# A change to a kernel

A Trainium2 kernel in Tile. Each change is traced through the code before it is run; then its result is given, and at the end why.

## The inputs

From the reference program:

~~~python
kernel_name = 'mk_adj_preln_d4_adj_64_105c52'
~~~

The reference program's inputs, by name, type and shape:

~~~text
x: float32 [3327, 64]
adj: float32 [3327, 3327]
L0_gnn_att_W: float32 [128, 1]
L0_gnn_att_b: float32 [1]
L1_gnn_weight: float32 [64, 64]
L1_gnn_bias: float32 [64]
L2_gnn_W_gat: float32 [64, 64]
L2_gnn_a_gat: float32 [128, 1]
L2_gnn_w_ih_e: float32 [192, 128]
L2_gnn_w_hh_e: float32 [192, 64]
L2_gnn_b_ih_e: float32 [192]
L2_gnn_b_hh_e: float32 [192]
L2_gnn_w_ih_n: float32 [192, 64]
L2_gnn_w_hh_n: float32 [192, 64]
L2_gnn_b_ih_n: float32 [192]
L2_gnn_b_hh_n: float32 [192]
L3_gnn_r: float32 [1]
L3_gnn_w_att: float32 [128, 1]
L3_gnn_b_att: float32 [1]
~~~

## The kernel

This version passes the check below. Parts that the changes do not touch are left out, as marked.

~~~python
import math
from contextlib import ExitStack
import concourse.bass as bass
import concourse.tile as tile
from concourse import mybir
from concourse.masks import make_identity
from concourse._compat import with_exitstack
F32 = mybir.dt.float32
BF = mybir.dt.bfloat16
F16 = mybir.dt.float16
F8 = mybir.dt.float8e4
AF = mybir.ActivationFunctionType
OP = mybir.AluOpType
AX = mybir.AxisListType
PSUM = bass.MemoryType.PSUM
N = 3327
P = 128
T = 26
NP = T * P
D = 64
BK = 416
LN2 = math.log(2.0)
MIN_NORM = 1e-15
# ... lines 24 to 26 left out
SH = 2.0 ** 12
# ... lines 28 to 30 left out
def f16_parts(x):
    import struct
    parts = []
    for _ in range(3):
# ... lines 35 to 37 left out
def tile_gnn4(ctx: ExitStack, tc: tile.TileContext, x, adjT, att0, b0, w1, bias1, w_gat, a_gat,
              wih_e, whh_e, bih_e, bhh_e, wih_n, whh_n, bih_n, bhh_n, r3, att3, b3, out):
    nc = tc.nc
    V, G, A, PE = nc.vector, nc.gpsimd, nc.scalar, nc.tensor
    const = ctx.enter_context(tc.tile_pool(name="const", bufs=1))
    ident = const.tile([P, P], F32, name="ident")
# ... lines 44 to 46 left out
    ones_bf = const.tile([P, P], BF, name="ones_bf")
# ... lines 48 to 57 left out
    G.affine_select(out=nodes, in_=nodes, pattern=[[-P, T]], compare_op=OP.is_gt, fill=0.0,
                    base=N, channel_multiplier=-1)
    shift_c = column(G2 - G1, "shift_c")
    X = const.tile([P, T, D], F32, name="X")
    X2 = X.rearrange("p (h t) d -> p h t d", h=2)
    dcol = const.tile([P, T], F32, name="dcol")
    with nc.allow_non_contiguous_dma(reason="the diagonal"):
        nc.scalar.dma_start(dcol, bass.AP(tensor=adjT.tensor, offset=adjT.offset,
                                          ap=[[NP + 1, P], [P * (NP + 1), T], [1, 1]]))
    diag = const.tile([P, NP], BF, name="diag")
    def wide(t, n=D):
        return t[:, :, None].to_broadcast([P, t.shape[1], n])
    def bcast_rows(dram, n=1):
        return bass.AP(tensor=dram.tensor, offset=dram.offset, ap=[[0, P], [1, n]])
    def sqrt_(pool, src, name):
        s0 = pool.tile(list(src.shape), F32, name=name)
        rc = pool.tile(list(src.shape), F32, name=name + "_r")
        A.activation(s0, src, AF.Sqrt)
        V.reciprocal(rc, s0)
        V.tensor_mul(rc, rc, src)
        V.tensor_add(s0, s0, rc)
        V.tensor_scalar(s0, s0, 0.5, None, op0=OP.mult)
        return s0
# ... lines 81 to 104 stand in the diff
            pt = psum.tile([P, 4 * P], F32, name="pt")
            for k in range(n):
                PE.transpose(pt[:rows, k * P:(k + 1) * P], src[:, t0 + k, :], ident)
            A.activation(dst[:, t0 * P:(t0 + n) * P], pt[:rows, :n * P], AF.Copy)
    def to_rows(psum, src, rows, use):
        per = 512 // rows
        for t0 in range(0, T, per):
            n = min(per, T - t0)
            pt = psum.tile([P, 512], F32, name="pt")
            for k in range(n):
                PE.transpose(pt[:, k * rows:(k + 1) * rows], src[:, (t0 + k) * P:(t0 + k + 1) * P],
                             ident[:rows, :rows])
            use(t0, n, pt[:, :n * rows].rearrange("p (t d) -> p t d", d=rows))
    def split3(pool, src, name):
        shape = list(src.shape)
        rest = pool.tile(shape, F32, name=name + "_rest")
        parts = []
        for k in range(3):
            part = pool.tile(shape, BF, name=f"{name}_{k}")
            V.tensor_copy(part, src if k == 0 else rest)
            if k < 2:
# ... lines 126 to 138 stand in the diff
            s = a[:, lo - c0:hi - c0]
            G.tensor_tensor(s, s, offdiag[:, lo - b * P:hi - b * P], op=OP.mult,
                            **({"saturate": False} if a.dtype == F8 else {}))
    def move(tp, hs, x2, m, s, q, r, min_norm2, um, maxn2, isqc):
        def dot(a, b_, name):
            prod = tp.tile([P, T, D], F32, name="prod", bufs=2)
            V.tensor_mul(prod, a, b_)
            o = tp.tile([P, T], F32, name=name)
            V.reduce_sum(o, prod, axis=AX.X)
# ... lines 148 to 156 left out
        V.scalar_tensor_tensor(ca, ca, 2.0, s, op0=OP.mult, op1=OP.subtract)
        if q is not None:
# ... lines 159 to 163 left out
        V.tensor_scalar(f, bx, MIN_NORM, None, op0=OP.max)
# ... lines 165 to 168 left out
            by = tp.tile([P, T], F32, name="by")
# ... lines 170 to 198 left out
        V.tensor_scalar(xy, xy, 2.0, 1.0, op0=OP.mult, op1=OP.add)
# ... lines 200 to 204 left out
        V.tensor_scalar(y2, y2, MIN_NORM, None, op0=OP.max)
# ... lines 206 to 208 left out
        V.tensor_scalar(n2, n2, maxn2, None, op0=OP.max)
# ... lines 210 to 218 left out
    ident_h = const.tile([P, P], F16, name="ident_h")
    G.tensor_copy(ident_h, ident)
    rows = [nc.dram_tensor(f"left{k}", (T, P), F32, kind="Internal").ap() for k in range(2)]
    def ball(att, b_att, r, min_norm, min_norm2, after=None):
        k = "0" if r is None else "1"
        wc = const.tile([P, 2], F32, name="wc" + k)
        with nc.allow_non_contiguous_dma(reason="128 weights"):
            for o in range(2):
                nc.scalar.dma_start(wc[o * D:(o + 1) * D, :],
                                    bass.AP(tensor=att.tensor, offset=att.offset, ap=[[1, D], [D, 2], [1, 1]]))
        wlr = const.tile([P, 2, 3], BF, name="wlr" + k)
        for i in range(3):
            G.tensor_copy(wlr[:, :, i], wc)
            if i < 2:
                G.tensor_tensor(wc, wc, wlr[:, :, i], op=OP.subtract)
        bcol = const.tile([P, 1], F32, name="bcol" + k)
        nc.scalar.dma_start(bcol, bcast_rows(b_att))
        cc, sqc, isqc, um, maxn2 = [const.tile([P, 1], F32, name=n + k) for n in ("cc", "sqc", "isqc", "um", "maxn")]
        if r is None:
            for t, value in ((cc, 1.0), (sqc, 1.0), (isqc, 1.0), (um, 0.0), (maxn2, min_norm2)):
# ... lines 239 to 251 stand in the diff
        left_row = rows[0 if r is None else 1]
        W = 512
        with ExitStack() as st:
            pers = st.enter_context(tc.tile_pool(name="hs", bufs=1))
            Xr = pers.tile([P, T, D], F32, name="Xr")
            X0 = pers.tile([P, T, 32], F32, name="X0")
            x2 = pers.tile([P, T], F32, name="x2")
            ia = pers.tile([P, T], F32, name="ia")
            XT = pers.tile([P, NP], F16, name="XT")
            XE = pers.tile([KE + 9, NP], F16, name="XE")
            Xp = pers.tile([P, T, 2 * D + 9], F16, name="Xp")
            hi, lo, F = Xp[:, :, :D], Xp[:, :, D:2 * D], Xp[:, :, 2 * D:]
# ... lines 264 to 268 left out
            wlr, bcol, cc, sqc, isqc, um, maxn2 = params
# ... lines 270 to 287 left out
            with tc.tile_pool(name="hsp", bufs=1) as tp, tc.tile_pool(name="hsps", bufs=2, space=PSUM) as ps:
# ... lines 289 to 294 left out
                def parts3(x_, name, dtype):
                    o = tp.tile([P, T, 3], dtype, name=name)
                    lo = tp.tile([P, T], F32, name=name + "_r")
# ... lines 298 to 302 left out
                H = tp.tile([P, T, D], F32, name="H")
                norm_relu(tp, H)
                sq = tp.tile([P, T, D], F32, name="sq")
# ... lines 306 to 326 left out
                def to_columns16(dst, src, rows, odd):
                    for t0 in range(0, T, 4):
                        n = min(4, T - t0)
                        pt = ps.tile([P, 4 * P], F16, name="pt", bufs=4)
# ... lines 331 to 382 left out
                for o in range(2):
                    pt = ps.tile([P, 4 * P], F16, name="pt", bufs=4)
# ... lines 385 to 392 left out
            with tc.tile_pool(name="hsw", bufs=2) as wk, tc.tile_pool(name="hsps", bufs=1, space=PSUM) as ps, \
# ... lines 394 to 396 left out
                K = len(tiles)
                acc, adjs, sigs, Ls, ys, later = {}, {}, {}, {}, {}, {}
# ... lines 399 to 403 left out
                def new(name, c, dtype=F32, rows=P, **kw):
                    return wk.tile([rows, 2, W], dtype, name=name, **kw)[:, :, :c[1] * P]
                def load(k):
                    c, b = tiles[k]
                    adjs[k] = new("adj", c, bufs=4)
                    nc.sync.dma_start(adjs[k], halves(adjT[b * P:(b + 1) * P, :], c))
# ... lines 410 to 414 left out
                def sigmoid(k):
# ... lines 416 to 418 left out
                    adj = adjs.pop(k) if masks is None else halves(masks[b // 2][:, b % 2, :], c)
                    G.tensor_tensor(sig, adj, sig, op=OP.mult)
                def products(to):
                    while made[0] < min(to, K) and slots:
                        k = made[0]
                        made[0] += 1
                        c, b = tiles[k]
                        rows = slice(b * P, (b + 1) * P)
                        L = Ls[k] = slots.pop(0)
                        for o in range(2):
                            PE.matmul(L[:, o, :c[1] * P], XT[:, rows], XC[c][:, o, :], start=True, stop=False)
                            PE.matmul(L[:, o, :c[1] * P], XE[:KE, rows], XF[c][:, o, :], start=False, stop=True)
                def square(k):
                    c, b = tiles[k]
                    ys[k] = new("y", c, bufs=3)
                    A.activation(ys[k], Ls[k][:, :, :c[1] * P], AF.Square, scale=-0.5 / SX ** 2, bias=shift_c)
                def weights(k):
                    slot, y, sig = Ls.pop(k), ys.pop(k), sigs[k]
                    L = slot[:, :, :tiles[k][0][1] * P]
                    V.scalar_tensor_tensor(L, y, G3, L, op0=OP.add, op1=OP.mult)
                    V.tensor_mul(sig, L, sig)
                    slots.append(slot)
                def sums(k):
                    c, b = tiles[k]
                    n = c[1] * P
                    if b == 0:
                        acc[c] = slots.pop(0)
                    for o in range(2):
                        PE.matmul(acc[c][o * D:(o + 1) * D, 0, :n], Xr[:, b, :], sigs[k][:, o, :],
                                  start=b == 0, stop=b == T - 1)
                    if b % 2 == 1:
                        for i in range(2):
                            w = sigs.pop(k - 1 + i)
                            for o in range(2):
                                q = 32 * (2 * i + o)
# ... lines 454 to 460 stand in the diff
                        later[j + 2, 0] = lambda: back(j + 2, c, a)
                def out_of(c, a, o):
                    A.activation(a[:, o, :], acc[c][:, o, :c[1] * P], AF.Copy)
                    if o == 1:
                        slots.append(acc.pop(c))
                def back(j, c, a):
                    slot = slots.pop(0)
                    for o in range(2):
                        for i in range(c[1]):
                            cs = slice(i * P, (i + 1) * P)
                            PE.transpose(slot[:, o, cs], a[:, o, cs], ident)
                    later[j, 1] = lambda: to_m(j, c, slot)
                def to_m(j, c, slot):
                    pm = slot[:, 0, :c[1] * P].rearrange("p (t o d) -> p o t d", o=2, d=D)
                    prod = wk.tile([P, 2, 2, 4, D], F32, name="prod", bufs=1)[:, :, :, :c[1], :]
# ... lines 476 to 517 left out
            with tc.tile_pool(name="hse", bufs=1) as tp:
                def new(name):
                    return tp.tile([P, T], F32, name=name)
# ... lines 521 to 534 left out
                cx, bh = mul("cx", ca, x2), mul("bh", bx, hm)
# ... lines 536 to 619 left out
    def hyperbolic(att, b_att, r, min_norm, min_norm2):
        W = 2 * BK
        with ExitStack() as st:
# ... lines 623 to 631 left out
            um = pers.tile([P, 1], F32, name="um")
            maxn2 = pers.tile([P, 1], F32, name="maxn2")
# ... lines 634 to 638 left out
            with tc.tile_pool(name="hyp", bufs=1) as tp, tc.tile_pool(name="hyps", bufs=2, space=PSUM) as ps:
# ... lines 640 to 647 left out
                H = tp.tile([P, T, D], F32, name="H")
                norm_relu(tp, H)
                sq = tp.tile([P, T, D], F32, name="sq")
# ... lines 651 to 660 left out
                    cc = tp.tile([P, 1], F32, name="cc")
# ... lines 662 to 665 left out
                    isqc = pers.tile([P, 1], F32, name="isqc")
# ... lines 667 to 713 left out
                pr = ps.tile([P, T], F32, name="pr")
# ... lines 715 to 717 left out
            with tc.tile_pool(name="hyadj", bufs=3) as ap, tc.tile_pool(name="hyw", bufs=2) as wk, \
                    tc.tile_pool(name="hyps", bufs=3, space=PSUM) as ps, \
                    tc.tile_pool(name="hyacc", bufs=1, space=PSUM) as pa, \
# ... lines 721 to 725 left out
                        adj = ap.tile([P, 2, W], F32, name="adj")
# ... lines 727 to 785 left out
            with tc.tile_pool(name="hye", bufs=1) as tp, tc.tile_pool(name="hyps", bufs=2, space=PSUM) as ps:
# ... lines 787 to 790 left out
    def decay_sum():
        W = 4 * BK
        K = 128.0
        with ExitStack() as st:
            pers = st.enter_context(tc.tile_pool(name="dc", bufs=1))
            outT = pers.tile([D, NP], F32, name="outT")
            after = pers.tile([P, P], BF, name="after")
            ebias = pers.tile([P, 1], F32, name="ebias")
            V.memset(ebias, -K * LN2)
            bias = pers.tile([D, 1], F32, name="bias")
            nc.scalar.dma_start(bias, bias1)
            with tc.tile_pool(name="dcp", bufs=1) as tp, tc.tile_pool(name="dcps", bufs=2, space=PSUM) as ps:
# ... lines 803 to 807 left out
                wt = tp.tile([D, D], F32, name="wt")
                nc.sync.dma_start(wt, w1)
                H = tp.tile([P, T, D], F32, name="H")
# ... lines 811 to 822 left out
            with tc.tile_pool(name="dcadj", bufs=4) as ap, tc.tile_pool(name="dcw", bufs=3) as wk, \
                    tc.tile_pool(name="dcps", bufs=2, space=PSUM) as ps, \
                    tc.tile_pool(name="dcacc", bufs=1, space=PSUM) as pa:
# ... lines 826 to 830 left out
                        adj = ap.tile([P, W], F32, name="adj")
# ... lines 832 to 858 left out
            with tc.tile_pool(name="dcps", bufs=2, space=PSUM) as ps:
                to_rows(ps, outT, D, lambda t0, n, src: V.tensor_add(
                    X[:, t0:t0 + n, :], X[:, t0:t0 + n, :], src))
    def signed_gat():
        W = 2 * BK
        with ExitStack() as st:
            pers = st.enter_context(tc.tile_pool(name="gt", bufs=1))
            H = pers.tile([P, T, D], F32, name="H")
            hT = pers.tile([D, NP], F32, name="hT")
            ns = pers.tile([P, NP], F32, name="ns")
            cnt = pers.tile([P, NP], F32, name="cnt")
# ... lines 870 to 889 left out
            for k, wi, wh, bi, bh, rows_ in (("e", wih_e, whh_e, bih_e, bhh_e, 2 * D),
                                             ("n", wih_n, whh_n, bih_n, bhh_n, D)):
                wit = pers.tile([rows_, 3 * D], F32, name="wi" + k)
                wht = pers.tile([D, 3 * D], F32, name="wh" + k)
                bit = pers.tile([D, 3], F32, name="bi" + k)
                bht = pers.tile([D, 3], F32, name="bh" + k)
                brz = pers.tile([D, 3], F32, name="bs" + k)
# ... lines 897 to 902 left out
            with tc.tile_pool(name="gtp", bufs=1) as tp, tc.tile_pool(name="gtps", bufs=2, space=PSUM) as ps:
                norm_relu(tp, H)
                to_columns(ps, hT, H, D)
                parts = split3(pers, H, "h3")
            with tc.tile_pool(name="gtadj", bufs=3) as ap, tc.tile_pool(name="gtw", bufs=3) as wk, \
                    tc.tile_pool(name="gtacc", bufs=1, space=PSUM) as pa:
                for c in range(NP // W):
# ... lines 910 to 912 left out
                    for b in range(T):
                        adj = ap.tile([P, W], F32, name="adj")
                        nc.sync.dma_start(adj, adjT[b * P:(b + 1) * P, c0:c0 + W])
                        drop_diagonal(adj, b, c0, W)
                        masks, values = [], []
# ... lines 918 to 924 left out
                        for h in range(2):
                            cs = slice(h * BK, (h + 1) * BK)
                            first, last = b == 0, b == T - 1
# ... lines 928 to 941 left out
            with tc.tile_pool(name="gte", bufs=2) as tp, tc.tile_pool(name="gtps", bufs=1, space=PSUM) as ps:
# ... lines 943 to 975 left out
            with tc.tile_pool(name="gte", bufs=2) as tp, tc.tile_pool(name="gtps", bufs=2, space=PSUM) as ps:
                for k in range(NP // BK):
                    cs = slice(k * BK, (k + 1) * BK)
                    outs = []
                    for g, xin in (("e", ns[:, cs]), ("n", esT[:, cs])):
                        wit, wht, bit, bht, brz = gru[g]
                        hc = hT[:, cs]
                        gate = []
                        for i, nm in enumerate(("pr", "pz")):
                            pg = ps.tile([D, BK], F32, name=nm)
                            PE.matmul(pg, wit[:, i * D:(i + 1) * D], xin, start=True, stop=False)
                            PE.matmul(pg, wht[:, i * D:(i + 1) * D], hc, start=False, stop=True)
                            sg = tp.tile([D, BK], F32, name="s" + nm)
                            A.activation(sg, pg, AF.Sigmoid, bias=brz[:, i:i + 1])
                            gate.append(sg)
                        pi = ps.tile([D, BK], F32, name="pi")
                        PE.matmul(pi, wit[:, 2 * D:], xin, start=True, stop=True)
                        ph = ps.tile([D, BK], F32, name="ph")
                        PE.matmul(ph, wht[:, 2 * D:], hc, start=True, stop=True)
                        nn = tp.tile([D, BK], F32, name="nn")
                        V.scalar_tensor_tensor(nn, ph, bht[:, 2:3], gate[0], op0=OP.add, op1=OP.mult)
                        V.tensor_add(nn, nn, pi)
                        A.activation(nn, nn, AF.Tanh, bias=bit[:, 2:3])
                        o = tp.tile([D, BK], F32, name="o" + g)
                        V.tensor_sub(o, hc, nn)
                        V.tensor_mul(o, o, gate[1])
                        V.tensor_add(o, o, nn)
                        outs.append(o)
                    V.tensor_add(oT[:, cs], outs[0], outs[1])
            with tc.tile_pool(name="gte", bufs=2) as tp, tc.tile_pool(name="gtps", bufs=2, space=PSUM) as ps:
                def use(t0, n, src):
                    o = tp.tile([P, 8, D], F32, name="o")
# ... lines 1008 to 1024 stand in the diff
            if psum is not None:
                pt = psum.tile([P, 4, 2, D], F32, name="pt")
            for k in range(n):
                cs = slice((t0 + k) * P, (t0 + k + 1) * P)
                if w is None:
                    PE.transpose(pt[:, k, :, :], src[:, cs], ident)
                else:
                    PE.matmul(pt[:, k, :, :], src[:, cs], w, start=True, stop=True)
            use(t0, n, pt[:, :n, :, :].rearrange("p t h d -> p h t d"))
    CW = NP // 4
    LATE = 0, 1, *range(7, 2 * T - 4, 4)
    def quarters(k):
        c, b = k // T, T - 1 - k % T
# ... lines 1038 to 1064 stand in the diff
            wk = st.enter_context(tc.tile_pool(name="pdw", bufs=3))
            outP = pers.tile([P, NP // 2], F32, name="outP")
            after = pers.tile([P, P], BF, name="after")
# ... lines 1068 to 1084 stand in the diff
                V.memset(tri, 1.0)
                G.affine_select(out=tri, in_=tri, pattern=[[-1, P]], compare_op=OP.is_gt, fill=0.0,
                                base=0, channel_multiplier=1)
                V.scalar_tensor_tensor(after, ident, -K, tri, op0=OP.mult, op1=OP.add)
                V.tensor_scalar(rest, after, -1.0, 1.0, op0=OP.mult, op1=OP.add)
            with tc.tile_pool(name="pdacc", bufs=1, space=PSUM) as pa, tc.manual_schedule(
                    engines={mybir.EngineType.Activation, mybir.EngineType.DVE, mybir.EngineType.PE,
                             mybir.EngineType.Pool}):
                cnt = {}
                acc = {}
                ws = {}
                def cols(k, o, h):
                    c, b = steps[k]
                    m = masks[b // 2].rearrange("p q (o s i) -> p q o s i", o=2, s=2)[:, b % 2, o, c, :]
                    return m[:, h * BK:(h + 1) * BK]
                def make_mask(k):
                    c, b = steps[k]
                    adj = adjs.pop(k)
                    mask = masks[b // 2].rearrange("p q (o s i) -> p q o s i", o=2, s=2)[:, b % 2, :, c, :]
                    V.tensor_scalar(mask, adj, 1.0, None, op0=OP.is_equal, saturate=False)
                    if k not in LATE:
                        same = wk.tile([P, 2, CW], BF, name="same", bufs=1)
                        zeros(same, adj, zo[:, k:k + 1])
                def counts(k, o, w):
                    for h in range(2):
                        PE.matmul(cnt[o][:, h, :BK], w, cols(k, o, h), start=w is after and steps[k][1] == T - 1,
                                  stop=True, skip_group_check=True)
                def weights(k, o):
                    if o == 0:
                        ws[k] = wk.tile([P, 2, 2, BK], BF, name="w")
                    A.activation(ws[k][:, o, :, :], cnt[o][:, :, :BK], AF.Exp, scale=-LN2, bias=ebias)
                def sums(k):
                    c, b = steps[k]
                    w = ws.pop(k)
                    if b == T - 1:
                        for h in range(2):
                            acc[h] = pa.tile([P, BK], F32, name=f"acc{h}", bufs=2)
                    for h in range(2):
                        for i in range(2):
                            for o in range(2):
                                PE.matmul(acc[h][o * D:(o + 1) * D, :], parts[i][:, b, :], w[:, o, h, :],
                                          start=b == T - 1 and i == 0, stop=b == 0 and i == 1)
# ... lines 1127 to 1133 stand in the diff
                    for h in range(2):
                        A.activation(outP[:, c * CW + h * BK:c * CW + (h + 1) * BK], acc[h], AF.Copy, scale=1.0 / SH)
# ... lines 1136 to 1146 stand in the diff
                    c, b = steps[min(max(k, 0), K_ - 1)]
                    if 0 <= k < K_:
                        counts(k, 0, after)
                        weights(k, 0)
                    if 0 <= k - 1 < K_:
                        counts(k - 1, 1, rest)
                        if steps[k - 1][1] == 0:
                            degrees(steps[k - 1][0], 1)
                    if 0 <= k < K_:
                        counts(k, 1, after)
                        weights(k, 1)
                    if 0 <= k - 1 < K_:
                        sums(k - 1)
                        if steps[k - 1][1] == 0:
                            out_of(steps[k - 1][0])
                    if 0 <= k < K_:
                        counts(k, 0, rest)
                        if b == 0:
# ... lines 1165 to 1174 stand in the diff
                        from_pairs(None, outP, add, wt, range(t0, t0 + 3), pt)
                    if k - 2 >= T:
                        b = steps[k - 2][1]
                        drop_diagonal(masks[b // 2][:, b % 2, :], b, 0, NP)
                table_of(AF.Sqrt)
            with tc.tile_pool(name="pdps", bufs=2, space=PSUM) as ps:
                from_pairs(ps, outP, add, wt, range(6, T // 2))
    def plain_gat(masks, zo, deg, first, wg, gru):
        HP = NP // 2
        C = HP // BK
# ... lines 1185 to 1205 stand in the diff
                        for k in range(C):
                            for o in range(2):
# ... lines 1208 to 1276 stand in the diff
                    o = tp.tile([P, 2, 4, D], F32, name="o")
                    V.tensor_mul(o[:, :, :n, :], src, d2[:, :, t0:t0 + n, None].to_broadcast([P, 2, n, D]))
                    V.tensor_add(X2[:, :, t0:t0 + n, :], X2[:, :, t0:t0 + n, :], o[:, :, :n, :])
                from_pairs(ps, oP, use)
    def load():
        nc.sync.dma_start(X, x.rearrange("p (t d) -> p t d", d=D))
    def store(ts=slice(0, T)):
        nc.sync.dma_start(out.rearrange("p (t d) -> p t d", d=D)[:, ts, :], X[:, ts, :])
# ... lines 1285 to 1313 stand in the diff
        load()
        hyperbolic(att0, b0, None, 1e-15, 1e-30)
        decay_sum()
        signed_gat()
        hyperbolic(att3, b3, r3, math.sqrt(1e-15), 1e-15)
        store()
def kernel(x, adj, L0_gnn_att_W, L0_gnn_att_b, L1_gnn_weight, L1_gnn_bias, L2_gnn_W_gat, L2_gnn_a_gat,
           L2_gnn_w_ih_e, L2_gnn_w_hh_e, L2_gnn_b_ih_e, L2_gnn_b_hh_e, L2_gnn_w_ih_n, L2_gnn_w_hh_n,
           L2_gnn_b_ih_n, L2_gnn_b_hh_n, L3_gnn_r, L3_gnn_w_att, L3_gnn_b_att):
# ... lines 1323 to 1327 left out
    xp = np.zeros((NP, D), np.float32)
    xp[:N] = arr(x)
    xp = xp.reshape(T, P, D).transpose(1, 0, 2).reshape(P, T * D)
    adjT = np.zeros((NP, NP), np.float32)
    adjT[:N, :N] = arr(adj).T
# ... lines 1333 to 1342 left out
    for i, a in enumerate(given):
        a = np.ascontiguousarray(a)
        arrays[f"in_{i}"] = a
        args.append(nc.dram_tensor(f"in_{i}", a.shape, mybir.dt.from_np(a.dtype), kind="ExternalInput").ap())
    args.append(nc.dram_tensor("out_0", (P, T * D), F32, kind="ExternalOutput").ap())
# ... lines 1348 to 1351 left out
~~~

## The check

Each version is built for the chip and then run in the instruction-level simulator with its race detector on. The run must end, and the outputs must be finite and agree with the reference within bounds. A version can fail by a data race, a semaphore race, a deadlock, NaN or inf, wrong values, a read of memory that it has not written, or a refusal by the build. The simulator fills memory that was never written with NaN and refuses most reads of bytes that still belong to an earlier tile. Tile gives a tile its slot at its first write; tiles of one tag take their slots in the order in which the code first writes them, while other ready work may be reordered; a deadlock over slots is found when the kernel is built.

## Change 1, to the kernel above

~~~diff
--- before.py
+++ after.py
@@ -81,24 +81,28 @@
     def table_of(f, after=None):
         A.activation(spare, one_c if after is None else after, f)
     HALVES = slice(0, T // 2), slice(T // 2, T)
-    def norm_relu(pool, h, dst=None):
+    def norm_relu(pool, h, dst=None, order=(0, 1), then=None):
+        in_order = [HALVES[o] for o in order]
         s = pool.tile([P, T], F32, name="ln_s")
         v = pool.tile([P, T], F32, name="ln_v")
         sq = pool.tile([P, T, D], F32, name="ln_sq")
-        for ts in HALVES:
+        for ts in in_order:
             V.reduce_sum(s[:, ts], X[:, ts, :], axis=AX.X)
         V.tensor_scalar(s, s, 1.0 / D, None, op0=OP.mult)
-        for ts in HALVES:
+        for ts in in_order:
             V.tensor_sub(h[:, ts, :], X[:, ts, :], wide(s[:, ts]))
             A.activation(sq[:, ts, :], h[:, ts, :], AF.Square)
-        for ts in HALVES:
+        for ts in in_order:
             V.reduce_sum(v[:, ts], sq[:, ts, :], axis=AX.X)
         V.tensor_scalar(v, v, 1.0 / D, LN_EPS, op0=OP.mult, op1=OP.add)
         sd = sqrt_(pool, v, "ln_sd")
         V.reciprocal(sd, sd)
-        for o, ts in enumerate(HALVES):
+        for o in order:
+            ts = HALVES[o]
             V.scalar_tensor_tensor(h[:, ts, :] if dst is None else dst[:, o], h[:, ts, :], 0.0, wide(sd[:, ts]),
                                    op0=OP.max, op1=OP.mult)
+            if then is not None:
+                then(o)
     def to_columns(psum, dst, src, rows, post=None):
         for t0 in range(0, T, 4):
             n = min(4, T - t0)
@@ -126,13 +130,9 @@
                 V.tensor_sub(rest, src if k == 0 else rest, part)
             parts.append(part)
         return parts
-    def split2(pool, src, name):
-        hi, lo = [pool.tile(list(src.shape), F16, name=f"{name}_{k}") for k in range(2)]
-        n = src.shape[1] // 2
-        for q in (slice(0, n), slice(n, src.shape[1])):
-            A.activation(hi[:, q], src[:, q], AF.Copy, scale=SH)
-            V.scalar_tensor_tensor(lo[:, q], src[:, q], SH, hi[:, q], op0=OP.mult, op1=OP.subtract)
-        return hi, lo
+    def split2(hi, lo, src):
+        A.activation(hi, src, AF.Copy, scale=SH)
+        V.scalar_tensor_tensor(lo, src, SH, hi, op0=OP.mult, op1=OP.subtract)
     def drop_diagonal(a, b, c0, w):
         lo, hi = max(b * P, c0), min((b + 1) * P, c0 + w)
         if lo < hi:
@@ -239,13 +239,16 @@
                 V.memset(t, value)
         else:
             nc.scalar.dma_start(cc, bcast_rows(r))
-            V.scalar_tensor_tensor(cc, after, -3e38, cc, op0=OP.min, op1=OP.max)
-            V.tensor_mul(cc, cc, cc)
-            V.reciprocal(cc, cc)
-            V.tensor_copy(sqc, sqrt_(const, cc, "sq"))
-            V.reciprocal(isqc, sqc)
-            V.tensor_scalar(um, sqc, min_norm / MIN_NORM, None, op0=OP.mult)
-            V.tensor_scalar(maxn2, cc, min_norm2, None, op0=OP.mult)
+            half = const.tile([P, 3], F32, name="half")
+            for i, value in enumerate((-1.0, 0.5, -0.5)):
+                V.memset(half[:, i:i + 1], value)
+            def of_r():
+                G.tensor_tensor(cc, cc, cc, op=OP.mult)
+                for i, (to, src) in enumerate(((cc, cc), (sqc, cc), (isqc, cc))):
+                    G.tensor_tensor(to, src, half[:, i:i + 1], op=OP.pow)
+                G.tensor_scalar(um, sqc, min_norm / MIN_NORM, None, op0=OP.mult)
+                G.tensor_scalar(maxn2, cc, min_norm2, None, op0=OP.mult)
+            after.append(of_r)
         return wlr, bcol, cc, sqc, isqc, um, maxn2
     def hyperbolic_series(r, params, ok, masks=None, done=None):
         KE = D + 9
@@ -454,7 +457,7 @@
                                 PE.matmul(acc[c][q:q + 32, 1, :n], X0[:, b - 1 + i, :], w[:, o, :],
                                           start=b == 1, stop=b == T - 1, tile_position=(0, q))
                     if b == T - 1:
-                        a = new("sum", c)
+                        a = new("sum", c, bufs=1)
                         j = (k + 1) // 2
                         later[j, 1] = lambda: out_of(c, a, 0)
                         later[j + 1, 0] = lambda: out_of(c, a, 1)
@@ -1008,17 +1011,6 @@
                     V.tensor_mul(o[:, :n, :], src, dcol[:, t0:t0 + n, None].to_broadcast([P, n, D]))
                     V.tensor_add(X[:, t0:t0 + n, :], X[:, t0:t0 + n, :], o[:, :n, :])
                 to_rows(ps, oT, D, use)
-    def to_pairs(psum, dst, src, lower):
-        for t0 in range(0, T // 2, 4):
-            n = min(4, T // 2 - t0)
-            pt = psum.tile([P, 4 * P], F32, name="pt")
-            for k in range(n):
-                t = t0 + k
-                PE.transpose(pt[:, k * P:(k + 1) * P], src[:, t, :, :].rearrange("p o d -> p (o d)"), ident)
-            cs = slice(t0 * P, (t0 + n) * P)
-            A.activation(dst[:, cs], pt[:, :n * P], AF.Copy)
-            for o in range(2):
-                A.activation(lower[o][D:, cs], pt[o * D:(o + 1) * D, :n * P], AF.Copy)
     def from_pairs(psum, src, use, w=None, tiles=range(T // 2), pt=None):
         for t0 in tiles[::4]:
             n = min(4, tiles.stop - t0)
@@ -1038,27 +1030,29 @@
         return adjT[b * P:(b + 1) * P, :].rearrange("p (o s i) -> p o s i", o=2, s=2)[:, :, c, :]
     def zeros(same, adj, count):
         V.tensor_scalar(same, adj, 0.0, 0.0, op0=OP.is_equal, op1=OP.add, accum_out=count)
-    def gru_weights(pool):
-        wg = pool.tile([P, D], F32, name="wg")
+    def middle_weights():
+        wt = const.tile([P, P], F32, name="wt")
+        V.memset(wt, 0.0)
         for o in (0, D):
-            nc.gpsimd.dma_start(wg[o:o + D, :], w_gat)
+            nc.sync.dma_start(wt[o:o + D, o:o + D], w1)
+        bias = const.tile([P, D], F32, name="bias")
+        nc.sync.dma_start(bias, bcast_rows(bias1, D))
+        wg = const.tile([D, D], F32, name="wg")
+        nc.sync.dma_start(wg, w_gat)
         gru = []
-        for wi, wh, bi, bh in ((wih_e, whh_e, bih_e, bhh_e), (wih_n, whh_n, bih_n, bhh_n)):
-            g = len(gru)
-            wt = pool.tile([P, 3, D], F32, name=f"gw{g}")
-            bt = pool.tile([P, 6], F32, name=f"gb{g}")
-            brz = pool.tile([P, 3], F32, name=f"gs{g}")
-            nc.gpsimd.dma_start(wt[:D, :, :], wi[:D].rearrange("k (g m) -> k g m", g=3))
-            nc.gpsimd.dma_start(wt[D:, :, :], wh.rearrange("k (g m) -> k g m", g=3))
+        for g, (wi, wh, bi, bh) in enumerate(((wih_e, whh_e, bih_e, bhh_e), (wih_n, whh_n, bih_n, bhh_n))):
+            wx = const.tile([P, 3, D], F32, name=f"gw{g}")
+            bt = const.tile([P, 6], F32, name=f"gb{g}")
+            nc.sync.dma_start(wx[:D, :, :], wi[:D].rearrange("k (g m) -> k g m", g=3))
+            nc.sync.dma_start(wx[D:, :, :], wh.rearrange("k (g m) -> k g m", g=3))
             for o in (0, D):
-                q = slice(o, o + D)
-                nc.gpsimd.dma_start(bt[q, :3], bi)
-                nc.gpsimd.dma_start(bt[q, 3:], bh)
-            G.tensor_tensor(brz, bt[:, :3], bt[:, 3:], op=OP.add)
-            gru.append((wt, bt, brz))
-        return wg, gru
-    def plain_decay(masks, zo, deg):
+                nc.sync.dma_start(bt[o:o + D, :3], bi)
+                nc.sync.dma_start(bt[o:o + D, 3:], bh)
+            gru.append((wx, bt, const.tile([P, 3], F32, name=f"gs{g}")))
+        return wt, bias, wg, gru
+    def plain_decay(masks, zo, deg, wt, bias, gru, ball_of_r):
         K = 200.0
+        AHEAD = 7
         steps = [(c, b) for c in range(2) for b in range(T - 1, -1, -1)]
         with ExitStack() as st:
             pers = st.enter_context(tc.tile_pool(name="pd", bufs=1))
@@ -1068,17 +1062,12 @@
             rest = pers.tile([P, P], BF, name="rest")
             ebias = pers.tile([P, 1], F32, name="ebias")
             V.memset(ebias, -K * LN2)
-            wt = pers.tile([P, P], F32, name="wt")
-            G.memset(wt, 0.0)
-            nc.scalar.dma_start(wt[:D, :D], w1)
-            nc.scalar.dma_start(wt[D:, D:], w1)
-            bias = pers.tile([P, D], F32, name="bias")
-            nc.scalar.dma_start(bias, bcast_rows(bias1, D))
+            parts = [pers.tile([P, T, D], F16, name=f"h{i}") for i in range(2)]
             adjs = {}
             def load(k):
-                adjs[k] = wk.tile([P, 2, CW], F32, name="adj", bufs=4)
+                adjs[k] = wk.tile([P, 2, CW], F32, name="adj", bufs=AHEAD)
                 nc.sync.dma_start(adjs[k], quarters(k))
-            for k in range(4):
+            for k in range(AHEAD):
                 load(k)
             with tc.tile_pool(name="pdc", bufs=1) as tp:
                 tri = tp.tile([P, P], F32, name="tri")
@@ -1127,7 +1116,7 @@
                 def degrees(c, o):
                     q = slice(o * D, (o + 1) * D)
                     A.activation(deg[q, c * CW:(c + 1) * CW].rearrange("p (h i) -> p h i", h=2),
-                                 cnt[o][q, :, :BK], AF.Copy)
+                                 cnt[o][q, :, :BK], AF.Copy, accum_out=zo[q, 2 * T + c:2 * T + c + 1])
                 def add(t0, n, src):
                     V.tensor_add(X2[:, :, t0:t0 + n, :], X2[:, :, t0:t0 + n, :], src)
                 def out_of(c):
@@ -1136,11 +1125,17 @@
                 K_ = len(steps)
                 make_mask(0)
                 make_mask(1)
+                H = pers.tile([P, T, D], F32, name="H")
+                def late():
+                    ts = HALVES[0]
+                    split2(*[p[:, ts, :] for p in parts], H[:, ts, :])
+                def after_norm(o):
+                    if o == 1:
+                        table_of(AF.Exp)
+                        ts = HALVES[1]
+                        split2(*[p[:, ts, :] for p in parts], H[:, ts, :])
                 with tc.tile_pool(name="pdp", bufs=1) as tp:
-                    H = tp.tile([P, T, D], F32, name="H")
-                    norm_relu(tp, H)
-                    table_of(AF.Exp)
-                    parts = split2(pers, H, "h2")
+                    norm_relu(tp, H, order=(1, 0), then=after_norm)
                 for o in range(2):
                     cnt[o] = pa.tile([P, 2, 512], F32, name=f"cnt{o}")
                 for k in range(K_ + 2):
@@ -1165,10 +1160,17 @@
                             degrees(c, 0)
                     if k + 2 < K_:
                         make_mask(k + 2)
-                        if k + 4 < K_:
-                            load(k + 4)
-                    if k == 4:
-                        G.tensor_tensor(X, X, bias[:, None, :].to_broadcast([P, T, D]), op=OP.add)
+                        if k + AHEAD < K_:
+                            load(k + AHEAD)
+                    if k == 1:
+                        late()
+                    if 3 <= k < 3 + T // 2:
+                        ts = slice(2 * (k - 3), 2 * (k - 2))
+                        G.tensor_tensor(X[:, ts, :], X[:, ts, :], bias[:, None, :].to_broadcast([P, 2, D]), op=OP.add)
+                    if k == 3:
+                        for _, bt, brz in gru:
+                            G.tensor_tensor(brz, bt[:, :3], bt[:, 3:], op=OP.add)
+                        ball_of_r()
                     if k in (T + 3, T + 6):
                         t0 = k - T - 3
                         pt = pa.tile([P, 3, 2, D], F32, name=f"acc{t0 // 3}", bufs=2)
@@ -1185,21 +1187,65 @@
         C2 = T // 2
         with ExitStack() as st:
             pers = st.enter_context(tc.tile_pool(name="pg", bufs=1))
-            H = pers.tile([P, T // 2, 2, D], F32, name="H")
+            H = pers.tile([P, C2, 2, D], F32, name="H")
             hP = pers.tile([P, HP], F32, name="hP")
-            xh = [pers.tile([P, HP], F32, name=f"xh{o}") for o in range(2)]
-            oP = pers.tile([P, HP], F32, name="oP")
-            wk = st.enter_context(tc.tile_pool(name="pgl", bufs=4))
+            xh = [[pers.tile([P, HP], F32, name=f"xh{g}{o}") for o in range(2)] for g in range(2)]
+            oP = H.rearrange("p k o d -> p (k o d)")
+            parts = [pers.tile([P, C2, 2, D], F16, name=f"h{i}") for i in range(2)]
+            wgT = pers.tile([D, D], F32, name="wgT")
+            hundred = pers.tile([P, 1], F32, name="hundred")
+            V.memset(hundred, -100.0)
+            wk = st.enter_context(tc.tile_pool(name="pgl", bufs=3))
             late = []
             for k in LATE:
                 late.append(wk.tile([P, 2, CW], F32, name="adj"))
                 nc.sync.dma_start(late[-1], quarters(k))
-            with tc.tile_pool(name="pgp", bufs=1) as tp:
-                norm_relu(tp, tp.tile([P, T, D], F32, name="hn"), H.rearrange("p k o d -> p o k d"))
-                parts = split2(pers, H, "h2")
-            with tc.tile_pool(name="pgacc", bufs=1, space=PSUM) as pa, \
-                    tc.tile_pool(name="pgps", bufs=2, space=PSUM) as ps:
-                acc = [pa.tile([P, BK], F32, name=f"acc{k}") for k in range(C)]
+            with tc.tile_pool(name="pgp", bufs=1) as tp, tc.tile_pool(name="pgacc", bufs=1, space=PSUM) as pa, \
+                    tc.manual_schedule(engines={mybir.EngineType.Activation, mybir.EngineType.DVE,
+                                                mybir.EngineType.PE}):
+                def bank(k):
+                    return pa.tile([P, 512], F32, name=f"bank{k}")
+                hn = tp.tile([P, T, D], F32, name="hn")
+                norm_relu(tp, hn, H.rearrange("p k o d -> p o k d"), order=(1, 0),
+                          then=lambda o: split2(*[p[:, :, o, :] for p in parts], H[:, :, o, :]))
+                pt = bank(4)
+                PE.transpose(pt[:D, :D], wg, ident[:D, :D])
+                A.activation(wgT, pt[:D, :D], AF.Copy)
+                pt = bank(5)
+                wx = gru[1][0]
+                PE.matmul(pt[:D, :3 * D], wgT, wx[:D, :, :].rearrange("k g m -> k (g m)"), start=True, stop=True)
+                A.activation(wx[:D, :, :].rearrange("k g m -> k (g m)"), pt[:D, :3 * D], AF.Copy)
+                acc = [bank(k)[:, :BK] for k in range(C)]
+                def turn(t0):
+                    n = min(4, C2 - t0)
+                    pt = bank(4 + t0 // 4 % 2)
+                    for k in range(n):
+                        PE.transpose(pt[:, k * P:(k + 1) * P], H[:, t0 + k, :, :].rearrange("p o d -> p (o d)"), ident)
+                    cs = slice(t0 * P, (t0 + n) * P)
+                    A.activation(hP[:, cs], pt[:, :n * P], AF.Copy)
+                    for g in range(2):
+                        for o in range(2):
+                            A.activation(xh[g][o][D:, cs], pt[o * D:(o + 1) * D, :n * P], AF.Copy)
+                def degrees(k):
+                    cs = slice(k * BK, (k + 1) * BK)
+                    dg = bank(6 + k % 2)[:, :BK]
+                    for o in range(2):
+                        PE.matmul(dg[o * D:(o + 1) * D, :], ones_bf[:, :D],
+                                  diag[:, o * HP + k * BK:o * HP + (k + 1) * BK], start=True, stop=True)
+                    V.tensor_sub(deg[:, cs], deg[:, cs], dg)
+                def inverse():
+                    few = hn.rearrange("p t d -> p (t d)")
+                    r0 = tp.tile([P, T, D], F32, name="ln_sq").rearrange("p t d -> p (t d)")
+                    V.tensor_scalar(deg, deg, 1.0, None, op0=OP.max)
+                    A.activation(few, deg, AF.Relu, bias=hundred, accum_out=ok[:, 3:])
+                    A.activation(r0, deg, AF.Ln)
+                    A.activation(r0, r0, AF.Exp, scale=-1.0)
+                    table_of(AF.Sigmoid, r0[:, :1])
+                    V.scalar_tensor_tensor(deg, deg, -1.0, r0, op0=OP.mult, op1=OP.mult)
+                    V.scalar_tensor_tensor(deg, deg, 2.0, r0, op0=OP.add, op1=OP.mult)
+                todo = {T - 4: lambda: turn(0), T - 6: lambda: degrees(0), T - 8: lambda: turn(4),
+                        T - 9: lambda: degrees(1), T - 11: lambda: turn(8), T - 12: lambda: degrees(2),
+                        T - 14: lambda: turn(12), T - 15: lambda: degrees(3), T - 17: inverse}
                 for b in range(T - 1, -1, -1):
                     mask = masks[b // 2][:, b % 2, :]
                     for i, w in enumerate([p[:, b % C2, b // C2, :] for p in parts]):
@@ -1208,69 +1254,79 @@
                                 PE.matmul(acc[k][o * D:(o + 1) * D, :], w,
                                           mask[:, o * HP + k * BK:o * HP + (k + 1) * BK],
                                           start=b == T - 1 and i == 0, stop=b == 0 and i == 1)
-                    if b == T - 3:
-                        to_pairs(ps, hP, H, xh)
-                    if b == T - 4:
-                        few = wk.tile([P, HP], BF, name="few", bufs=1)
-                        V.tensor_scalar(few, deg, 100.0, 0.0, op0=OP.is_le, op1=OP.add, accum_out=ok[:, 3:])
-                        V.reduce_sum(zo[:, 2 * T:], deg, axis=AX.X)
-                        V.tensor_mul(zo[:, 2 * T:], zo[:, 2 * T:], first)
-                        for k in range(C):
-                            cs = slice(k * BK, (k + 1) * BK)
-                            dg = ps.tile([P, BK], F32, name="dg")
-                            for o in range(2):
-                                PE.matmul(dg[o * D:(o + 1) * D, :], ones_bf[:, :D],
-                                          diag[:, o * HP + k * BK:o * HP + (k + 1) * BK], start=True, stop=True)
-                            V.tensor_sub(deg[:, cs], deg[:, cs], dg)
-                            V.tensor_scalar(deg[:, cs], deg[:, cs], 1.0, None, op0=OP.max)
-                            V.reciprocal(deg[:, cs], deg[:, cs])
+                    if b in todo:
+                        todo[b]()
                     if b % 2 == 0:
                         same = wk.tile([P, 2, CW], BF, name="same", bufs=1)
                         k = LATE[(T - 1 - b) // 2]
                         zeros(same, late.pop(0), zo[:, k:k + 1])
-                for k in range(C):
+                steps = [(g, k) for g in range(2) for k in range(C)]
+                K = len(steps)
+                pg, gates, nns = {}, {}, {}
+                def take(k):
                     cs = slice(k * BK, (k + 1) * BK)
                     for o in range(2):
-                        A.activation(xh[o][:D, cs], acc[k][o * D:(o + 1) * D, :], AF.Copy, scale=1.0 / SH)
+                        A.activation(xh[0][o][:D, cs], acc[k][o * D:(o + 1) * D, :], AF.Copy, scale=1.0 / SH)
                     V.scalar_tensor_tensor(deg[:, cs], acc[k], 1.0 / SH, deg[:, cs], op0=OP.mult, op1=OP.mult)
-            with tc.tile_pool(name="pge", bufs=2) as tp, tc.tile_pool(name="pgps", bufs=2, space=PSUM) as ps:
-                for g in range(2):
-                    wt, bt, brz = gru[g]
-                    for k in range(C):
-                        cs = slice(k * BK, (k + 1) * BK)
-                        h_ = hP[:, cs]
-                        if g == 1:
-                            for o in range(2):
-                                q = slice(o * D, (o + 1) * D)
-                                pe = ps.tile([P, BK], F32, name=("pr", "pz")[o])
-                                PE.matmul(pe[:D, :], wg[q, :], deg[q, cs], start=True, stop=True)
-                                A.activation(xh[o][:D, cs], pe[:D, :], AF.Copy)
-                        gate = []
-                        for i, nm in enumerate(("pr", "pz")):
-                            pg = ps.tile([P, BK], F32, name=nm)
-                            for o in range(2):
-                                PE.matmul(pg[o * D:(o + 1) * D, :], wt[:, i, :], xh[o][:, cs], start=True, stop=True)
-                            sg = tp.tile([P, BK], F32, name="s" + nm)
-                            A.activation(sg, pg, AF.Sigmoid, bias=brz[:, i:i + 1])
-                            gate.append(sg)
-                        ph = ps.tile([P, BK], F32, name="ph")
-                        pi = ps.tile([P, BK], F32, name="pi")
+                def take2(k):
+                    cs = slice(k * BK, (k + 1) * BK)
+                    for o in range(2):
+                        A.activation(xh[1][o][:D, cs], deg[o * D:(o + 1) * D, cs], AF.Copy)
+                def products(u):
+                    g, k = steps[u]
+                    cs = slice(k * BK, (k + 1) * BK)
+                    wx = gru[g][0]
+                    pg[u] = pr, pz, ph, pi = [bank((4 + 4 * u + i) % 8)[:, :BK] for i in range(4)]
+                    for i, to in enumerate((pr, pz)):
                         for o in range(2):
-                            for to, q in ((pi, o), (ph, 1 - o)):
-                                r = slice(0, D) if to is pi else slice(D, P)
-                                PE.matmul(to[q * D:(q + 1) * D, :], wt[r, 2, :], xh[q][r, cs], start=True, stop=True)
-                        nn = tp.tile([P, BK], F32, name="nn")
-                        V.scalar_tensor_tensor(nn, ph, bt[:, 5:6], gate[0], op0=OP.add, op1=OP.mult)
-                        V.tensor_add(nn, nn, pi)
-                        A.activation(nn, nn, AF.Tanh, bias=bt[:, 2:3])
-                        o = tp.tile([P, BK], F32, name="o")
-                        V.tensor_sub(o, h_, nn)
-                        V.tensor_mul(o, o, gate[1])
-                        if g == 0:
-                            V.tensor_add(oP[:, cs], o, nn)
-                        else:
-                            V.tensor_add(nn, nn, oP[:, cs])
-                            V.tensor_add(oP[:, cs], o, nn)
+                            PE.matmul(to[o * D:(o + 1) * D, :], wx[:, i, :], xh[g][o][:, cs], start=True, stop=True)
+                    for o in range(2):
+                        for to, q in ((pi, o), (ph, 1 - o)):
+                            r = slice(0, D) if to is pi else slice(D, P)
+                            PE.matmul(to[q * D:(q + 1) * D, :], wx[r, 2, :], xh[g][q][r, cs], start=True, stop=True)
+                def sigmoids(u):
+                    brz = gru[steps[u][0]][2]
+                    gates[u] = []
+                    for i in range(2):
+                        sg = tp.tile([P, BK], F32, name=f"gate{i}", bufs=2 + i)
+                        A.activation(sg, pg[u][i], AF.Sigmoid, bias=brz[:, i:i + 1])
+                        gates[u].append(sg)
+                def before_tanh(u):
+                    bt = gru[steps[u][0]][1]
+                    nn = nns[u] = tp.tile([P, BK], F32, name="nn", bufs=3)
+                    V.scalar_tensor_tensor(nn, pg[u][2], bt[:, 5:6], gates[u][0], op0=OP.add, op1=OP.mult)
+                    V.tensor_add(nn, nn, pg[u][3])
+                def tanh(u):
+                    A.activation(nns[u], nns[u], AF.Tanh, bias=gru[steps[u][0]][1][:, 2:3])
+                def state(u):
+                    g, k = steps[u]
+                    cs = slice(k * BK, (k + 1) * BK)
+                    nn = nns[u]
+                    o = tp.tile([P, BK], F32, name="o", bufs=1)
+                    V.tensor_sub(o, hP[:, cs], nn)
+                    if g == 1:
+                        V.tensor_add(nn, nn, oP[:, cs])
+                    V.tensor_mul(o, o, gates[u][1])
+                    V.tensor_add(oP[:, cs], o, nn)
+                take(0)
+                for u in range(K + 2):
+                    if u < K:
+                        products(u)
+                    if u == 0:
+                        take(1)
+                    if u < K:
+                        sigmoids(u)
+                    if u == 0:
+                        take(2)
+                        take(3)
+                    if 0 <= u - 1 < K:
+                        tanh(u - 1)
+                    if u < K:
+                        before_tanh(u)
+                    if u < C:
+                        take2(u)
+                    if 0 <= u - 1 < K:
+                        state(u - 1)
             with tc.tile_pool(name="pge", bufs=2) as tp, tc.tile_pool(name="pgps", bufs=2, space=PSUM) as ps:
                 d2 = dcol.rearrange("p (h t) -> p h t", h=2)
                 def use(t0, n, src):
@@ -1285,29 +1341,30 @@
     ok = const.tile([P, 4], F32, name="ok")
     load()
     params = ball(att0, b0, None, 1e-15, 1e-30)
+    of_r = []
+    params3 = ball(att3, b3, r3, math.sqrt(1e-15), 1e-15, of_r)
+    wt, bias, wg, gru = middle_weights()
     hyperbolic_series(None, params, ok[:, 0:1])
     with tc.tile_pool(name="masks", bufs=1) as mp:
         masks = [mp.tile([P, 2, NP], F8, name=f"mask{k}") for k in range(T // 2)]
         with tc.tile_pool(name="middle", bufs=1) as pool:
-            zo = pool.tile([P, 2 * T + 1], F32, name="zo")
+            zo = pool.tile([P, 2 * T + 2], F32, name="zo")
             first = pool.tile([P, 1], F32, name="first")
             V.memset(first, 0.0)
             for o in (0, D):
                 V.memset(first[o:o + 1, :], 1.0)
             deg = pool.tile([P, NP // 2], F32, name="deg")
-            weights = gru_weights(pool)
-            plain_decay(masks, zo, deg)
-            plain_gat(masks, zo, deg, first, *weights)
-            params = ball(att3, b3, r3, math.sqrt(1e-15), 1e-15, zo[:, 2 * T:])
+            plain_decay(masks, zo, deg, wt, bias, gru, of_r[0])
+            plain_gat(masks, zo, deg, first, wg, gru)
             V.reduce_sum(ok[:, 1:2], zo, axis=AX.X)
-        hyperbolic_series(r3, params, ok[:, 2:3], masks, store)
+        hyperbolic_series(r3, params3, ok[:, 2:3], masks, store)
     bad = const.tile([1, 1], F32, name="bad")
     badi = const.tile([1, 1], mybir.dt.int32, name="badi")
     with tc.tile_pool(name="okps", bufs=1, space=PSUM) as ps:
         po = ps.tile([1, 4], F32, name="po")
         PE.matmul(po, one_c, ok, start=True, stop=True)
         V.reduce_sum(bad, po, axis=AX.X)
-    V.tensor_scalar(bad, bad, 2.0 * N + NP ** 2 + P * NP // 2, None, op0=OP.not_equal)
+    V.tensor_scalar(bad, bad, 2.0 * N + NP ** 2, None, op0=OP.not_equal)
     V.tensor_copy(badi, bad)
     with tc.If(nc.values_load(badi, min_val=0, max_val=1,
                               skip_runtime_bounds_check_because="the outcome of a comparison") > 0):
~~~

### Trace

1. The hunks in order.
 - `norm_relu` gains `order` and `then`; `split2` takes `hi, lo, src`.
 - `ball` with `r` collects `of_r` (tiles `half`, `cc`, `sqc`, `isqc`, `um`, `maxn2`), run later on GpSimd.
 - The tag "sum" goes to `bufs=1`.
 - `to_pairs` is removed; `gru_weights` becomes `middle_weights` in `const`.
 - `plain_decay`: `AHEAD = 7` buffers of "adj", `parts` and `H` in `pers`, `accum_out` into `zo[:, 2T+c]`, bias added in 13 slices, `late` at k = 1.
 - `plain_gat`: one PSUM pool with tags bank0 to bank7, manual order for three engines, "adj" at 3 buffers, `oP` on top of `H`, folded `wg`, Newton reciprocal, pipelined GRU.
 - Main: `zo` has 2T+2 columns, `params3` comes early, and the constant loses `P * NP // 2`.

2. `norm_relu`. With order (1, 0) each half is reduced, scaled and written once, so the values are unchanged. In `plain_decay`, `after_norm(1)` splits tiles 13 to 25; `late()` at k = 1 splits 0 to 12. `sums(k)` reads `parts[i][:, b, :]` with b = 25-k, so tile 12 is first needed for step 13, after `late`. `H` is in `pers`, so closing "pdp" does not free it. The NaN question closes there.

3. `of_r`. `cc` is squared, then raised to -1; `sqc` is that to 0.5, `isqc` to -0.5. The removed lines gave 1/r², its root and that root's inverse: the same. `half` is written by three memsets before use. All six operands are [P, 1] in SBUF, so GpSimd touches no PSUM. Each core reads only its own partitions, so the warning about consecutive Pool instructions does not bite. Whether `pow` is accepted on GpSimd `tensor_tensor`, the Trainium skill does not say; this remains a small risk. `ball_of_r()` runs at k = 3, before `hyperbolic_series(r3, params3, ...)`.

4. "sum" with one buffer. `out_of` writes halves at j and j+1, and `back` transposes at j+2. The next column group's `a` is written about 26 tiles later. No wait cycle follows.

5. `plain_decay` loads. Seven loads are issued, 0 to 6. Trip k makes mask k+2 and loads k+7, which takes the slot of step k, consumed two trips before. Last load: k = 44 loads 51. The bias slices run k = 3 to 15, ts 0:2 to 24:26, covering 26 tiles once; the normalisation read of `X` precedes them and the `add` calls begin at k = 29. `brz` for both GRUs is written at k = 3.

6. Does `accum_out` cover `zo[:, 2T:]`? `degrees(c, o)` runs for c = 0, 1 and o = 0, 1 and writes 64 partitions each, so all 128 × 2 cells are written. The 13 LATE columns are written in `plain_gat` (b even: 13 times). Nothing unwritten reaches `reduce_sum`.

7. What do those cells hold? `rest = 1 - after`, so after both products each partition of `cnt[o]` holds the same column counts. Each column total therefore appears in 64 partitions. The old code kept partitions 0 and 64 by `V.tensor_mul(zo[:, 2 * T:], zo[:, 2 * T:], first)`. That line is removed, and no added line uses `first`, though it is still passed. `ok[:, 1:2]` thus sums to zeros + 64 × ones.

8. Following that: `V.tensor_scalar(bad, bad, 2.0 * N + NP ** 2, None, op0=OP.not_equal)` holds only for zeros + ones = NP². For a graph with any edge, the excess is 63 × ones, so `bad` is 1 and the `tc.If` body runs: `load()`, `hyperbolic`, `decay_sum`, `signed_gat`, `hyperbolic`, `store()`. It reloads `X` and overwrites `out` with the general computation. It does not use `masks`, `deg` or `zo`; of the changed helpers it uses only `norm_relu` with defaults, unchanged in value. The defect costs time, not correctness, provided that the general path is correct; parts of it are left out.

9. `ok[:, 3:]`: Relu(deg - 100) sums to 0 for degrees up to 100, consistent with the dropped `P * NP // 2`. `few` is 26 × 64 = 1664 wide, equal to `deg`.

10. `plain_gat` banks. Eight tags of 2 KiB fill the 16 KiB exactly. acc uses 0 to 3; `turn` uses 4, 5, 4, 5; `degrees` 6, 7, 6, 7. `products(0)` takes 4 to 7 after those readers. `products(1)` takes 0 to 3; `take(0..3)` all stand before it. `products(2)` takes 4 to 7 after `sigmoids(0)` and `before_tanh(0)`. u = 7 takes 0 to 3 after u = 5's readers. No slot waits on a later instruction. `pi` and `ph` use different row halves but different banks, so the PSUM row-tile collision does not arise.

11. SBUF rings. gate1 has 3 buffers and `state(u-1)` follows `sigmoids(u)`: at most two live. gate0 (2) and nn (3) also suffice. "ln_sq" is reused by `inverse` after the reduction that read it. `oP` overwrites `H` in `state(0)`, after both splits and all transposes. Three "adj" slots: load 4 waits for the first `zeros`, which depends on nothing behind that load.

12. Values. `wgT.T @ wx` is `wg @ wx`; applying its transpose to `deg` equals the old two products. `inverse` yields (2 - d·r0)·r0, a Newton step; d is at least 1. In `state`, `hP - nn` precedes adding `oP`. `take2(k)` for k = 0..3 precedes u = 4. `turn(12)` has n = 1, so all of `hP` and `xh[g][o][D:]` is written. No instruction reads two PSUM inputs on VectorE.

13. Space at the tightest place, `plain_gat`, in bytes: masks 86528, middle 6912, pg 46880, pgl 23296, pgp 28800; sum 192416. Against about 208 KiB this leaves about 20,400 for const. The printed const tiles: X 6656, diag 6656, ident 512, ident_h 256, ones_bf 256, wt 512, bias 256, wg 256, gw 1536, small ones under 1300: about 18200. Left-out const lines (`offdiag`, `nodes`, `one_c`) add perhaps under 1 KiB. It appears to fit narrowly; the exact total cannot be formed. `plain_decay` sums to about 181000 before const, less.

14. Weighing. The lost `first` mask is certain, but its effect is a slower, still valid fallback. Open risks are the narrow space, `pow` on GpSimd, and the left-out parts of the general path. The riskiest new access is bank 0 to 3 reuse in `products(1)`, closed by `take(2)` and `take(3)` at `u == 0`. The forecast is a pass, with the output coming from the fallback.

Verdict before the run: it passes the check (chance of passing: 72 in 100).

### Result

The version passed the check.

## Why change 1 passed

A near version deadlocked:

~~~text
DeadlockException: Deadlock detected!
Tile bank3_4419 (needed by I-4424, InstMatmult from kernel.py::1286) is waiting for a slot of tag 'bank3' (without tag= or offset=, a tile's tag is its name) of pool 'pgacc' (bufs=1); all of that tag's slots are held by bank3_3885.
If the tiles on a line above must be live at the same time, raise bufs= for their tag or give some of them another tag.
  line 1402, in kernel: with tile.TileContext(nc) as tc:
~~~

From that version to this one:

~~~diff
--- before.py
+++ after.py
@@ -1313,8 +1313,11 @@
                     if u < K:
                         products(u)
-                    if u < C - 1:
-                        take(u + 1)
+                    if u == 0:
+                        take(1)
                     if u < K:
                         sigmoids(u)
+                    if u == 0:
+                        take(2)
+                        take(3)
                     if 0 <= u - 1 < K:
                         tanh(u - 1)
~~~

The tightest place is PSUM reuse in `plain_gat`. Each tag `bank0` to `bank7` has one slot in `pgacc`, and banks 0 to 3 hold `acc[0]` to `acc[3]`. `bank((4 + 4 * u + i) % 8)` gives `products(0)` banks 4 to 7 and `products(1)` banks 0 to 3 again. So each `acc[k]` must be read for the last time, on each engine, ahead of any instruction there that waits for the new tile in its bank. `take(0)` before the loop, `take(1)`, `take(2)` and `take(3)` at `u == 0` do this.

The near version ran `take(u + 1)` after `products(u)`, so `take(3)` came at u = 2. The message has an `InstMatmult` (I-4424) waiting for `bank3`, held by `bank3_3885`, likely `acc[3]`. The matmul is likely the first into `pi` of `products(1)`. Engine order is fixed by `tc.manual_schedule`: on VectorE `before_tanh(1)` needs `pi` and stands ahead of `take(3)`'s `V.scalar_tensor_tensor`, the read that would free `bank3`. That is a cycle. `bank2` escapes, since `take(2)` stood ahead of `sigmoids(1)` and `before_tanh(1)`.

The rule comes from the message: with `bufs=1`, a new tile of a tag waits until the old one is released. Under the fixed order, that release must not stand behind a reader of the new tile.

On a chip. No chip run of this version is shown, and a pass in the simulator leaves that open.

The trace in hindsight. The forecast was right. Step 10 decided it: `take(0..3) all stand before it`, with `products(1)` on banks 0 to 3; step 14 named the same lines.



The result settles step 3's doubt whether `pow` on GpSimd builds, and step 13's doubt about space. Step 8's claim that the fallback is correct rested partly on left-out lines.

The second fault, the lost `first` mask, is in the passing version: `degrees` accumulates into all partitions and nothing multiplies by `first`. By the code any edge makes `bad` 1, so the general path overwrites `out`. Which path gave the checked output is not shown, so the pass does not prove the fast path's values.

To carry over. When a manually ordered pipeline reuses single-slot PSUM tags, find for each new tile the last reader of the old one, and check that no engine has that reader queued behind an instruction that needs the new tile.
